# Deferring each chunk's window accumulation and attribute split by one stage, driven by a per-stage table

A Trainium2 kernel in raw Bass, reviewed for correctness before it was run.

## The reference

~~~python
import numpy as np
import jax
import jax.numpy as jnp
def _softmax(x, axis=-1):
    return jax.nn.softmax(x, axis=axis)
def _gelu(x):
    return jax.nn.gelu(x, approximate=True)
def _silu(x):
    return jax.nn.silu(x)
def _sigmoid(x):
    return jax.nn.sigmoid(x)
def _layernorm(x, axis=-1, eps=1e-05):
    m = jnp.mean(x, axis=axis, keepdims=True)
    v = jnp.var(x, axis=axis, keepdims=True)
    return (x - m) / jnp.sqrt(v + eps)
def _scatter_add(tgt, idx, src, axis=0):
    return tgt.at[idx].add(src)
def _segment_sum(src, seg, n):
    return jax.ops.segment_sum(src, seg, n)
kernel_name = 'mk_gnn_resnorm_d2_gnn_r8_fd6dff'
def setup_inputs(seed: int=0):
    np.random.seed(seed)
    _w = jnp.asarray
    def _rec_inputs():
        import jax
        import jax.numpy as jnp
        _gk = jax.random.key(seed)
        x = -0.0009044 + 1 * jax.random.normal(jax.random.fold_in(_gk, 1), (12500, 16), jnp.float32)
        src = jax.random.randint(jax.random.fold_in(_gk, 2), (400000,), 0, 12500, jnp.int32)
        dst = jax.random.randint(jax.random.fold_in(_gk, 3), (400000,), 0, 12500, jnp.int32)
        _o = jnp.argsort(dst, stable=True)
        src = src[_o]
        dst = dst[_o]
        edge_attr_16 = 0.000189758 + 1.00013 * jax.random.normal(jax.random.fold_in(_gk, 11), (400000, 16), jnp.float32)
        edge_attr_2 = jax.random.uniform(jax.random.fold_in(_gk, 12), (400000, 2), jnp.float32, 0.0, 1)
        return (x, src, dst, edge_attr_16, edge_attr_2)
    x, src, dst, edge_attr_16, edge_attr_2 = _rec_inputs()
    def _L0_gnn_setup():
        import jax, jax.numpy as jnp
        import numpy as np
        N_NODES = 12500
        N_EDGES = 400000
        N_CH = 16
        DT_MIN, DT_MAX = (0.01, 2.0)
        EPS = 1e-06
        key = jax.random.key(seed)
        k1, k2, k3 = jax.random.split(key, 3)
        u = jax.random.normal(k1, (N_NODES, N_CH), dtype=jnp.float32)
        edge_index = jax.random.randint(k2, (2, N_EDGES), 0, N_NODES, dtype=jnp.int64)
        edge_attr = jax.random.uniform(k3, (N_EDGES, 2), dtype=jnp.float32)
        dt = jnp.full((1,), 0.2, dtype=jnp.float32)
        g = jnp.full((1,), 9.81, dtype=jnp.float32)
        return {'u': u, 'edge_index': edge_index, 'edge_attr': edge_attr, 'dt': dt, 'g': g}
    _L0_gnn_all = _L0_gnn_setup()
    _L0_gnn_in = {k: v for k, v in _L0_gnn_all.items() if k in ('dt', 'g')}
    del _L0_gnn_all
    def _L1_gnn_setup():
        import jax, jax.numpy as jnp
        import numpy as np
        N_NODES = 12500
        N_EDGES = 400000
        D_FEAT = 16
        key = jax.random.key(seed)
        k1, k2, k3 = jax.random.split(key, 3)
        x = jax.random.normal(k1, (N_NODES, D_FEAT), dtype=jnp.float32)
        edge_index = jax.random.randint(k2, (2, N_EDGES), 0, N_NODES, dtype=jnp.int64)
        edge_attr = jax.random.normal(k3, (N_EDGES, D_FEAT), dtype=jnp.float32)
        return {'x': x, 'edge_index': edge_index, 'edge_attr': edge_attr}
    _L1_gnn_all = _L1_gnn_setup()
    _L1_gnn_in = {k: v for k, v in _L1_gnn_all.items() if k in ()}
    del _L1_gnn_all
    return {'x': x, 'src': src, 'dst': dst, 'edge_attr_16': edge_attr_16, 'edge_attr_2': edge_attr_2, 'L0_gnn_dt': _L0_gnn_in['dt'], 'L0_gnn_g': _L0_gnn_in['g']}
def reference(x, src, dst, edge_attr_16, edge_attr_2, L0_gnn_dt, L0_gnn_g):
    import jax
    import jax.numpy as jnp
    def _L0_gnn_ref(u, edge_index, edge_attr, dt, g):
        import jax, jax.numpy as jnp
        import numpy as np
        N_NODES = 12500
        N_EDGES = 400000
        N_CH = 16
        DT_MIN, DT_MAX = (0.01, 2.0)
        EPS = 1e-06
        src, dst = (edge_index[0], edge_index[1])
        N = u.shape[0]
        dx = jnp.maximum(edge_attr[:, 0], EPS)
        inv_dx = 1.0 / dx
        slope_e = edge_attr[:, 1] * inv_dx
        diff = (u[dst] - u[src]) * inv_dx[:, None]
        d1 = jax.ops.segment_sum(diff, dst, num_segments=N) - jax.ops.segment_sum(diff, src, num_segments=N)
        slope_edge = jnp.broadcast_to(slope_e[:, None], (slope_e.shape[0], u.shape[1]))
        S = jax.ops.segment_sum(slope_edge, dst, num_segments=N)
        dt_c = jnp.clip(dt, DT_MIN, DT_MAX)
        u_next = u - dt_c * (u * d1 + g * S)
        return u_next
    def _L1_gnn_ref(x, edge_index, edge_attr):
        import jax, jax.numpy as jnp
        import numpy as np
        N_NODES = 12500
        N_EDGES = 400000
        D_FEAT = 16
        nb_node = x.shape[0]
        dst = edge_index[1]
        sums = jax.ops.segment_sum(edge_attr, dst, num_segments=nb_node)
        counts = jax.ops.segment_sum(jnp.ones((edge_attr.shape[0],), dtype=edge_attr.dtype), dst, num_segments=nb_node)
        denom = jnp.where(counts > 0, counts, jnp.ones_like(counts))
        return sums / denom[:, None]
    edge_index = jnp.stack([src, dst])
    x = _layernorm(x + _L0_gnn_ref(x, edge_index, edge_attr_2, L0_gnn_dt, L0_gnn_g), axis=-1)
    x = _layernorm(x + _L1_gnn_ref(x, edge_index, edge_attr_16), axis=-1)
    return x
_drawn_inputs = setup_inputs
def setup_inputs(seed=0):
    import zlib
    import numpy as np
    out = dict(_drawn_inputs(seed))
    spreads = {}
    factors = {}
    for name, (base, spread) in spreads.items():
        noise = np.random.default_rng([zlib.crc32(name.encode()), seed]).standard_normal(out[name].shape)
        drawn = base * np.exp(spread * noise) if base else spread * noise
        out[name] = jnp.asarray(drawn.astype(out[name].dtype))
    for name, factor in factors.items():
        out[name] = (out[name] * factor).astype(out[name].dtype)
    return out
~~~

## The kernel before

This version passed the check below.

Parts that the change does not touch are left out, as marked.

~~~python
import concourse.bass as bass
from concourse import mybir
from contextlib import ExitStack
def gnn_kernel(nc, x, src, dst, edge_attr_16, edge_attr_2, dt_in, g_in, out):
    f32, bf16, f16, i32 = mybir.dt.float32, mybir.dt.bfloat16, mybir.dt.float16, mybir.dt.int32
    ALU = mybir.AluOpType
    ACT = mybir.ActivationFunctionType
    AX = mybir.AxisListType.X
    ds = bass.ds
    P = 128
    NODES, F = x.shape
    EDGES = src.shape[0]
    J = 25
    CH = P * J
    C = EDGES // CH
    assert C * CH == EDGES and C % 2 == 1 and C <= P and C >= 7
    LO = P // F
    HI = -(-NODES // LO)
    HB = -(-HI // 32) * 8
    HCOL = 4 * HB
    WIN = 112
    SPL = 3
    HLV = 2
    V = 2 * F + 2
    ONE = V - 1
    PADN = NODES + 140
    XR = 125
    XC = NODES // XR
    HT = -(-HI // P)
    FULLH = NODES // LO // P
    SIXTEENS = XR // 16 * 16
    RING, LEAD = 13, 12
    assert XR == C
    assert NODES <= 1 << 14 and WIN == 16 * 7
    EPS = 1e-5
    xparts_d = nc.dram_tensor("xparts_d", [PADN, SPL * F], bf16, kind="Internal").ap()
    rel_d = nc.dram_tensor("rel_d", [C, CH], f16, kind="Internal").ap()
# ... lines 38 to 42 left out
    with ctx:
        def sb(name, shape, dt):
            return ctx.enter_context(nc.sbuf_tensor(name, shape, dt))
        def pb(name, shape, dt):
            return ctx.enter_context(nc.psum_tensor(name, shape, dt))
        def sem(name):
            return ctx.enter_context(nc.semaphore(name))
# ... lines 50 to 69 left out
        SPREAD = J * HLV * LO * F
# ... lines 71 to 98 left out
        ones = sb("ones", [P, P], f32)
        zeros = sb("zeros", [P, P], bf16)
        lim = sb("lim", [P, 4], f32)
        more_i = sb("more_i", [P, 2], i32)
        more_f = sb("more_f", [P, 1], f32)
        base_diag = sb("base_diag", [P, P], f32)
        base_all = sb("base_all", [P, P], f32)
        base_tab = sb("base_tab", [1, P], i32)
        more_tab = sb("more_tab", [1, P], i32)
        gdt = sb("gdt", [P, 4], f32)
        ps_src = pb("ps_src", [P, 4, 512], f32)
        ps_x = pb("ps_x", [P, 3, 512], f32)
        ps_w = pb("ps_w", [P, 512], f32)
        PER = 10
        TPB = 512 * 4 // (P * 2)
        turned = ps_x[:, :, :].rearrange("p q n -> p (q n)").bitcast(bf16).rearrange("p (j e) -> p j e", e=P)
        turned_last = ps_w[:, 0:P // 2].bitcast(bf16)
        further_node = fin_mem[:, :].bitcast(bf16)[:, 0:J * P].rearrange("p (j e) -> p j e", e=P)
        x_rows = dst_sum[0:XR, 0:XC * F]
        x_rest = dst_sum[0:XR, XC * F:2 * XC * F].rearrange("p (n f) -> p n f", f=F)
        CLEAR = (2 * XC * F, 2 * XC * F + CH)
# ... lines 120 to 199 left out
        PAIRS = (C - 3) // 2
        def bc(ap, axis, n):
            u = ap.unsqueeze(axis)
            shape = list(u.shape)
            shape[axis] = n
            return u.to_broadcast(shape)
        def later(base, g, first):
            return nc.s_assert_within(base + (g - first + 1) * WIN, 0, NODES - 1,
                                      skip_runtime_bounds_check_because="windows are counted up to the one that holds the greatest dst")
        def further_span(eng, c):
            return nc.values_load_multi_w_load_instructions(more_tab[0:1, ds(c, 2)], engines=[eng.engine], min_val=0, max_val=C * (NODES // WIN))[1]
        def further_in(eng, span, body):
            first, last = span
            with eng.If(last > first):
                with eng.Fori(first, last) as g:
                    body(g, first)
        HALF = LO // 2
# ... lines 217 to 220 left out
        NF = HT * P
# ... lines 222 to 225 left out
        tmp_all = rest_v[:, HCOL + NF:HCOL + 2 * NF].rearrange("p (h m) -> p h m", h=HT)
        attr = dst_hots[:, :].bitcast(f32)[:, 0:NF].rearrange("p (h m) -> p h m", h=HT)
        known = nodes_mem[:, :].bitcast(f32)[:, 0:NF].rearrange("p (h m) -> p h m", h=HT)
        stat = big[:, HT * LO * V:HT * LO * V + 5 * HT * LO]
        H2 = HT // 2
        def stats(q, i=None):
            lo, hi = {None: (0, HT), 0: (0, H2), 1: (H2, HT)}[i]
            return stat[:, q * HT * LO + lo * LO:q * HT * LO + hi * LO]
        assert H2 <= 8 and HT - H2 <= 8
        TURN_AT, PART_AT = 2, 5
        TAIL = NODES * F - FULLH * P * P
        TROW, TCOL = TAIL // P, TAIL % P
        SUM_AT, ROWS_AT = 11, 0
        FIVES = J // 5
        EARLY = 3
        LATE_AT = {2: 1, 3: 1, 8: 2}
        PIECES = {0: ["x_of_dst"], 1: ["x_in", "attr_parts", "rel2", "dst_hot"], 2: ["dst_hot"], 3: ["dst_hot"], 4: ["dst_hot"], 5: ["dst_hot", "diff"],
                  6: ["pay", "lo"], 7: ["scale"], 9: ["scaled"], 10: ["left"], 11: ["parts"], 12: ["dst_rel"],
                  14: ["spread"], 15: ["spread"], 17: ["spread"], 18: ["spread"], 21: ["spread"], 22: ["spread", "slope"], 24: ["window", "attr_left"]}
        FIRST_PIECES = {0: ["dst_rel", "slope", "attr_left"]}
        SECOND_PIECES = {0: ["rel2"] + ["dst_hot"] * 5 + ["attr_parts", "dst_rel", "x_of_dst", "x_in", "lo", "diff", "pay", "scale", "scaled", "left", "parts", "slope"] +
                            ["spread"] * 6 + ["window", "attr_left"]}
        FIRST_HALF = ["dst_rel", "slope", "attr_left"]
        A_STEPS, B_STEPS = 2, 20
        NSTEP = A_STEPS + B_STEPS
        HOTS_FREE, HOTS_READY = 5, 2
        def slot(j):
            return j % RING
        @block.sync
        def _(sp):
            def load_src(c, b):
                sp.dma_start(src_i[:, b, :], src_v[ds(c, 1), :, :].rearrange("o p j -> (o p) j")).then_inc(src_loaded[b], 16)
            def load_dst(c, b):
                sp.dma_start(dst_i[:, b, :], dst_v[ds(c, 1), :, :].rearrange("o p j -> (o p) j")).then_inc(dst_loaded[b], 16)
            def load_a2(c, b):
                sp.dma_start(a2[:, b, :], a2_v[ds(c, 1), :, :].rearrange("o p j -> (o p) j")).then_inc(a2_loaded[b], 16)
            def load_a16(c, b):
                sp.dma_start(a16[:, b, :], a16_v[ds(c, 1), :, :].rearrange("o p j -> (o p) j")).then_inc(a16_loaded[b], 16)
            def load_rel(c):
                sp.dma_start(rel_all[:, :, :].rearrange("p j e -> p (j e)"), rel_d[ds(c, 1), :].to_broadcast([P, CH])).then_inc(rel_loaded, 16)
            def load_window(c):
                base = sp.value_load(base_tab[0:1, ds(c, 1)], min_val=0, max_val=NODES - 1)
                sp.dma_start(xwin[0:WIN, :], xparts_d[ds(base, WIN), :]).then_inc(win_loaded, 16)
            load_src(0, 0)
            dst_rows = dst.rearrange("(c e) -> c e", e=CH)
# ... lines 271 to 287 left out
            def reload_src(n, b):
                sp.wait_ge(pay_ready if isinstance(n, int) and n == 0 else lo_ready, n + 1)
                load_src(n + 2, b)
            def reload_edges(m, b):
# ... lines 292 to 335 left out
        def _(pool):
# ... lines 337 to 340 left out
            def gather(k, b, pace=None, first=None):
                pool.wait_ge(src_loaded[b], k * 16 + 16)
                pool.sem_inc(gather_begun, 1)
                for j in range(J):
# ... lines 345 to 347 left out
                    if first is not None and j % GROUP == 0 and first[j // GROUP] is not None:
                        pool.wait_ge(*first[j // GROUP])
                        pool.sem_inc(gather_begun, 1)
                    nc.gpsimd.indirect_dma_start(
                        x_src[:, b, j * F:(j + 1) * F], None, x[:, :],
                        bass.IndirectOffsetOnAxis(ap=src_i[:, b, j:j + 1], axis=0)).then_inc(gathered[b], 16)
            AHEAD, GROUP = 10, 5
# ... lines 355 to 361 left out
            nc.gpsimd.tensor_tensor(attr.rearrange("p h (l f) -> p (h l) f", f=F),
                                    sum_f.rearrange("p h l v -> p (h l) v")[:, :, F + 1:2 * F + 1],
                                    bc(stat[:, 2 * HT * LO:3 * HT * LO], 2, F), ALU.mult).then_inc(attr_ready, 1)
        @block.scalar
        def _(act):
# ... lines 367 to 375 left out
            act.wait_ge(zeros_ready, 1)
            act.dma_start(xparts_d[NODES:NODES + P, :], zeros[:, 0:SPL * F]).then_inc(xparts_stored, 16)
            act.dma_start(xparts_d[NODES + P:PADN, :], zeros[0:PADN - NODES - P, 0:SPL * F]).then_inc(xparts_stored, 16)
            act.wait_ge(xparts_ready, 1)
            act.dma_start(xparts_rows[0:SIXTEENS, :], split_rows[0:SIXTEENS, :]).then_inc(xparts_stored, 16)
            act.dma_start(xparts_rows[SIXTEENS:XR, :], split_rows[SIXTEENS:XR, :]).then_inc(xparts_stored, 16)
            nc.scalar.copy(dst_sum[:, 0:CLEAR[0]], zeros[:, 0:1].to_broadcast([P, CLEAR[0]])).then_inc(sums_clear, 1)
            nc.scalar.copy(dst_sum[:, CLEAR[1]:PADN], zeros[:, 0:1].to_broadcast([P, PADN - CLEAR[1]])).then_inc(sums_clear, 1)
            act.wait_ge(dst_max_ready, 1)
            nc.scalar.copy(dst_sum[:, CLEAR[0]:CLEAR[1]], zeros[:, 0:1].to_broadcast([P, CH])).then_inc(sums_clear, 1)
            def take_turned():
                for q in range(3):
                    nc.scalar.copy(further_node[0:WIN, q * TPB:(q + 1) * TPB, :], turned[0:WIN, q * TPB:(q + 1) * TPB, :])
                return nc.scalar.copy(further_node[0:WIN, J - 1, :], turned_last[0:WIN, :])
            def further_rows(n):
                base = act.value_load(base_tab[0:1, ds(n, 1)], min_val=0, max_val=NODES - 1)
                span = further_span(act, n)
                def more(g, first):
                    act.wait_ge(more_x, g + 1)
                    act.dma_start(xwin_more[0:WIN, :], xparts_d[ds(later(base, g, first), WIN), :]).then_inc(more_loaded, 16)
                    act.wait_ge(more_turned, g + 1)
                    take_turned().then_inc(more_evac, 1)
                further_in(act, span, more)
            def finish(n):
                further_rows(n)
                if isinstance(n, int) and n == 0:
                    act.wait_ge(lo_ready, 1)
                    nc.scalar.copy(lo_rows[:, :, :, :], bc(lo_hot[:, :, :], 3, F)).then_inc(lo_rows_ready, 1)
                act.wait_ge(pay_ready, n + 1)
                nc.scalar.copy(parts[:, :, 0, 0:F + 1], pay[:, :, :]).then_inc(part0_ready, 1)
                act.wait_ge(scaled_ready, n + 1)
                if not (isinstance(n, int) and n == 0):
                    act.wait_ge(spread_ready, n * FIVES)
                nc.scalar.copy(halves[:, :, 0, :], scaled[:, :, :]).then_inc(half0_ready, 1)
                act.wait_ge(left_ready, n + 1)
                nc.scalar.copy(parts[:, :, 1, 0:F + 1], left[:, :, 0:F + 1]).then_inc(part1_ready, 1)
                if not (isinstance(n, int) and n == 0):
                    act.wait_ge(lo_ready, n + 1)
                    nc.scalar.copy(lo_rows[:, :, :, :], bc(lo_hot[:, :, :], 3, F)).then_inc(lo_rows_ready, 1)
            def begin(m, k, b, first=False):
                act.wait_ge(a16_loaded[b], k * 16 + 16)
                if not first:
                    act.wait_ge(window_done, m)
                nc.scalar.copy(parts[:, :, 0, F + 1:2 * F + 1], a16[:, b, :].rearrange("p (j f) -> p j f", f=F)).then_inc(attr0_ready, 1)
                act.wait_ge(attr_left_ready, m + 1)
                nc.scalar.copy(parts[:, :, 1, F + 1:2 * F + 1], left[:, :, F + 1:2 * F + 1]).then_inc(attr1_ready, 1)
            def node_hot(m, b):
                act.wait_ge(rel_loaded, m * 16 + 16)
                if not (isinstance(m, int) and m == 0):
                    act.wait_ge(x_dst_ready, m)
                nc.scalar.activation(node_of_dst[:, :, :], rel_all[:, :, :], ACT.Abs, bias=row_neg[:, 0:1], scale=1.0).then_inc(node_diff_ready, 1)
                act.wait_ge(node_diff_ready, m + 1)
                nc.scalar.activation(node_of_dst[:, :, :], node_of_dst[:, :, :], ACT.Relu, bias=ones[:, 0:1], scale=-1.0).then_inc(node_hot_ready, 1)
            act.wait_ge(row_neg_ready, 1)
            node_hot(0, 0)
            begin(0, 0, 0, first=True)
            act.wait_ge(tables_ready, 1)
            act.wait_ge(xparts_stored, 64)
            act.wait_ge(rel_stored, 32)
            node_hot(1, 1)
            finish(0)
            node_hot(2, 0)
            begin(1, 0, 1)
            with act.Fori(0, PAIRS - 1) as i:
                for b in range(2):
                    finish(i * 2 + (b + 1))
                    node_hot(i * 2 + (b + 3), 1 - b)
                    begin(i * 2 + (b + 2), i + 1, b)
            finish(C - 4)
            node_hot(C - 2, 1)
            begin(C - 3, PAIRS, 0)
            finish(C - 3)
            node_hot(C - 1, 0)
            begin(C - 2, PAIRS, 1)
            finish(C - 2)
            begin(C - 1, PAIRS + 1, 0)
            finish(C - 1)
            act.wait_ge(src_done, 1)
            act.wait_ge(hi_hot_free, C * J + LEAD)
            for q in (0, 2):
                nc.scalar.copy(src_t[:, q * HB:(q + 1) * HB], ps_src[:, q, 0:HB]).then_inc(src_in[0], 1)
            def half(t, i):
                return t[:, 0:H2, :] if i == 0 else t[:, H2:HT, :]
            for n in range(2):
                for i in range(2):
                    act.wait_ge(centred, n * 2 + i + 1)
                    nc.scalar.activation(half(tmp_all, i), half(u_all, i), ACT.Square).then_inc(squared, 1)
                for i in range(2):
                    act.wait_ge(var_ready, n * 2 + i + 1)
                    nc.scalar.activation(stats(1, i), stats(0, i), ACT.Sqrt, scale=1.0 / F, bias=lim[:, 3:4]).then_inc(std_ready, 1)
        @block.tensor
        def _(pe):
            pe.wait_ge(tab_sum, 1)
            nc.tensor.matmul(ps_w[0:1, 0:C], lim[0:C, 0:1], ident[0:C, 0:C], start=True, stop=True)
            nc.tensor.matmul(ps_w[0:1, P:P + C + 1], more_f[0:C, :], before[0:C, 0:C + 1], start=True, stop=True)
            nc.tensor.matmul(ps_w[:, 2 * P:2 * P + C], ones[0:C, :], base_diag[0:C, 0:C], start=True, stop=True).then_inc(tab_sum, 1)
            pe.wait_ge(gi_done, 3)
            for q in range(4):
                nc.tensor.matmul(ps_src[:, q, 0:HB], zeros[:, :], col_h[:, q * HB:(q + 1) * HB], start=True, stop=False)
            def turn(hots):
                for j in range(J):
                    last = nc.tensor.transpose(turned[0:WIN, j, :] if j < 3 * TPB else turned_last[0:WIN, :], hots[:, j, :], ident_b[:, :])
                return last
            def take_row(nodes, window, j):
                return nc.tensor.matmul(ps_x[:, j // PER, (j % PER) * SPL * F:(j % PER + 1) * SPL * F],
                                        nodes[0:WIN, j, :], window, start=True, stop=True)
            def take_rows(nodes, window):
                for j in range(J):
                    last = take_row(nodes, window, j)
# ... lines 485 to 488 left out
            def sums(hots):
                for j in range(J):
                    last = take_sum(hots, j)
                return last
            def x_of_dst(m):
                pe.wait_ge(win_loaded, m * 16 + 16)
                pe.wait_ge(node_hot_ready, m + 1)
                take_rows(node_of_dst, xwin[0:WIN, :]).then_inc(x_dst_ready, 1)
            def further_rows(n):
                span = further_span(pe, n)
                def more(g, first):
                    pe.wait_ge(more_hot, g + 1)
                    turn(more_node).then_inc(more_turned, 1)
                    pe.wait_ge(more_loaded, g * 16 + 16)
                    pe.wait_ge(more_evac, g + 1)
# ... lines 504 to 557 left out
            def stage(c, finish, begin):
                if finish:
                    span = further_rows(c + 1)
                for j in range(J):
                    if j % 5 == 0:
                        pe.wait_ge(spread_ready, c * FIVES + (j // 5 + 1))
                    if j == SUM_AT and finish:
                        pe.wait_ge(dst_hot_ready, c + 2)
                        pe.wait_ge(parts_ready, c + 2)
                        pe.wait_ge(win_added, c + 1)
                    if j == ROWS_AT and begin:
                        pe.wait_ge(win_loaded, c * 16 + 48)
# ... lines 570 to 585 left out
            stage(C - 1, False, False)
            nc.tensor.matmul(ps_w[0:1, 0:1], ident[:, 0:1], ident[:, 0:1], start=True, stop=True).then_inc(src_done, 1)
            for h in range(HT):
                n = min(P, HCOL - h * P)
                q = (h * P + n - 1) // HB
                pe.wait_ge(src_in[0], q // 2 + 1)
                if q:
                    pe.wait_ge(src_in[1], (q + 1) // 2)
                nc.tensor.transpose(turned_src[0:n, h if h < H2 else h + 8 - H2, :], src_t[:, h * P:h * P + n], ident[:, :]).then_inc(fin_ps, 1)
        @block.vector
        def _(dve):
            v = nc.vector
            count = [0]
            def step(ins):
                count[0] += 1
                ins.then_inc(dve_step, 1)
            def settle(base=0):
                dve.wait_ge(dve_step, base + count[0])
            v.memset(zeros[:, :], 0.0).then_inc(zeros_ready, 1)
            step(v.memset(ones[:, :], 1.0))
            v.memset(top[:, :], 0.0).then_inc(hi_hot_free, LEAD)
            v.memset(x_fin[:, FULLH, :], 0.0).then_inc(x_fin_clear, 1)
            step(v.memset(lim[:, :], 0.0))
            v.memset(dx[:, :], 0.0).then_inc(more_x, 1)
            v.memset(w[:, :], 0.0).then_inc(more_a, 1)
            v.memset(more_rel[:, :], 0.0).then_inc(more_b, 1)
            step(v.memset(parts[:, :, :, :], 0.0))
            dve.wait_ge(gi_done, 3)
            step(v.tensor_copy(col_f[:, :], col_i[:, :]))
            step(v.tensor_copy(row_f[:, :], row_i[:, :]))
            v.tensor_scalar(row_neg[:, :], row_i[:, :], -1.0, None, ALU.mult).then_inc(row_neg_ready, 1)
            settle()
            step(v.memset(lim[:, 3:4], EPS))
# ... lines 619 to 625 left out
            dve.wait_ge(xpart0_ready, 1)
            v.tensor_tensor(x_rest, xr, x_split[:, :, 0, :], ALU.subtract).then_inc(xrest_ready, 1)
            dve.wait_ge(dst_all_loaded, 32)
            step(v.tensor_reduce(lim[0:C, 0:1], dst_all, AX, ALU.min))
            dve.wait_ge(xrest_ready, 1)
            dve.wait_ge(xpart1_ready, 1)
            v.tensor_tensor(x_split[:, :, 2, :], x_rest, x_split[:, :, 1, :], ALU.subtract).then_inc(xparts_ready, 1)
            settle()
            v.tensor_scalar(rel_split.rearrange("c (j p) -> c j p", p=P), dst_all.rearrange("c (p j) -> c j p", j=J),
                            lim[0:C, 0:1], None, ALU.subtract).then_inc(rel_ready, 1)
            v.tensor_reduce(lim[0:C, 1:2], dst_all, AX, ALU.max).then_inc(dst_max_ready, 1)
            dve.wait_ge(dst_max_ready, 1)
            step(v.tensor_tensor(more_i[0:C, 0:1], lim[0:C, 1:2], lim[0:C, 0:1], ALU.subtract))
# ... lines 639 to 644 left out
            step(v.tensor_single_scalar(more_i[0:C, 1:2], more_i[0:C, 0:1], 16, ALU.arith_shift_right))
            settle()
            v.tensor_copy(more_f[0:C, :], more_i[0:C, 1:2]).then_inc(tab_sum, 1)
            dve.wait_ge(tab_sum, 2)
            step(v.tensor_copy(base_tab[0:1, 0:C], ps_w[0:1, 0:C]))
            step(v.tensor_copy(more_tab[0:1, 0:C + 1], ps_w[0:1, P:P + C + 1]))
            settle()
            v.tensor_copy(base_all[:, 0:C], ps_w[:, 2 * P:2 * P + C]).then_inc(tables_ready, 1)
            dve.wait_ge(tables_ready, 1)
            start = count[0]
            def x_dst_add(out_t):
                for q in range(3):
                    n = min(PER, J - q * PER)
                    yield v.tensor_reduce(out_t[:, q * PER:q * PER + n, :],
                                          ps_x[:, q, 0:n * SPL * F].rearrange("p (j k f) -> p j f k", k=SPL, f=F), AX, ALU.add)
            done = {}
            def finish(n, k, b, piece, base_step):
                def settle_here(mark=None):
                    dve.wait_ge(dve_step, base_step + (count[0] if mark is None else done[mark]))
                if piece == "x_of_dst":
                    done["span"] = span = further_span(dve, n)
                    done["base"] = dve.value_load(base_tab[0:1, ds(n, 1)], min_val=0, max_val=NODES - 1)
                    dve.wait_ge(x_dst_ready, n + 1)
                    dve.wait_ge(dst_rel_ready, n + 1)
                    for ins in x_dst_add(x_dst):
                        step(ins)
                    step(v.tensor_scalar(more_rel[:, :], dst_rel[:, b, :], 0.0, None, ALU.add))
                    done["x"] = count[0]
                    def more(g, first):
                        settle_here()
                        dve.wait_ge(more_a, g * 5 + 1)
                        v.tensor_scalar(more_rel[:, :], more_rel[:, :], float(-WIN), None, ALU.add).then_inc(more_a, 1)
                        dve.wait_ge(more_a, g * 5 + 2)
                        v.tensor_tensor(more_node[:, :, :], bc(more_rel[:, :], 2, WIN), bc(col_f[:, 0:WIN], 1, J), ALU.is_equal).then_inc(more_hot, 1)
                        dve.wait_ge(more_x, g + 2)
                        for ins in x_dst_add(x_dst_more):
                            ins.then_inc(more_a, 1)
                        dve.wait_ge(more_a, g * 5 + 5)
                        v.tensor_tensor(x_dst[:, :, :], x_dst[:, :, :], x_dst_more[:, :, :], ALU.add).then_inc(more_a, 1)
                    further_in(dve, span, more)
                if piece == "attr_parts":
                    dve.wait_ge(attr_left_ready, n + 1)
                    dve.wait_ge(attr1_ready, n + 1)
                    v.tensor_tensor(parts[:, :, 2, F + 1:2 * F + 1], left[:, :, F + 1:2 * F + 1], parts[:, :, 1, F + 1:2 * F + 1], ALU.subtract)
                if piece == "lo":
# ... lines 690 to 694 left out
                    step(v.tensor_copy(hi_f[:, b, :], hi_i[:, :]))
                    v.tensor_tensor(lo_hot[:, :, :], bc(lo_i[:, :], 2, LO), bc(col_i[:, 0:LO], 1, J), ALU.is_equal).then_inc(lo_ready, 1)
                if piece == "x_in":
                    settle_here("x")
                    dve.wait_ge(more_a, done["span"][1] * 5 + 1)
                    dve.sem_inc(x_dst_added, 1)
                if piece == "diff":
# ... lines 702 to 704 left out
                if piece == "pay":
                    settle_here()
                    v.tensor_tensor(pay[:, :, 0:F], x_dst[:, :, :], bc(w[:, :], 2, F), ALU.mult).then_inc(pay_ready, 1)
                if piece == "scale":
                    dve.wait_ge(pay_ready, n + 1)
# ... lines 710 to 718 left out
                if piece == "scaled":
                    settle_here("unscale")
                    v.tensor_tensor(scaled[:, :, :], pay[:, :, 0:F], bc(unscale[:, :], 2, F), ALU.mult).then_inc(scaled_ready, 1)
                if piece == "left":
                    dve.wait_ge(part0_ready, n + 1)
                    v.tensor_tensor(left[:, :, 0:F + 1], pay[:, :, :], parts[:, :, 0, 0:F + 1], ALU.subtract).then_inc(left_ready, 1)
                if piece == "parts":
                    dve.wait_ge(scaled_ready, n + 1)
# ... lines 727 to 730 left out
                    dve.wait_ge(part1_ready, n + 1)
                    v.tensor_tensor(parts[:, :, 2, 0:F + 1], left[:, :, 0:F + 1], parts[:, :, 1, 0:F + 1], ALU.subtract).then_inc(parts_ready, 1)
                if piece == "rel2":
                    dve.wait_ge(dst_rel_ready, n + 1)
                    step(v.tensor_copy(dst_rel2[:, :, :], bc(dst_rel[:, b, :], 2, 2)))
                    done["rel2"] = count[0]
                if piece == "dst_hot":
# ... lines 738 to 740 left out
                    if at == 0:
                        settle_here("rel2")
                        if not (isinstance(n, int) and n == 0):
                            dve.wait_ge(win_sum_ready, n)
                    ins = v.tensor_tensor(dst_of_node[:, five, :].rearrange("p j (n t) -> p j n t", t=2),
                                          bc(col_h[:, 0:WIN].rearrange("p (n t) -> p n t", t=2), 1, 5),
# ... lines 747 to 749 left out
                    else:
                        step(ins)
                if piece == "spread":
                    at = done.setdefault(piece, 0)
                    done[piece] += 1
                    if at == 0:
                        settle_here("half1")
                        dve.wait_ge(lo_rows_ready, n + 1)
                    spread_half(n, at // 2, at % 2)
                if piece == "window":
                    span, base = done["span"], done["base"]
                    dve.wait_ge(win_sum_ready, n + 1)
                    if not (isinstance(n, int) and n == 0):
                        dve.wait_ge(win_added, n)
                    win = dst_sum[0:SPL * V, ds(base, WIN)]
                    v.tensor_tensor(win, win, ps_w[0:SPL * V, 0:WIN], ALU.add).then_inc(win_added, 1)
                    step(v.tensor_scalar(more_rel[:, :], dst_rel[:, b, :], 0.0, None, ALU.add))
                    def more(g, first):
                        settle_here()
                        dve.wait_ge(win_added, n + 1)
                        dve.wait_ge(more_b, g * 2 + 1)
                        v.tensor_scalar(more_rel[:, :], more_rel[:, :], float(-WIN), None, ALU.add).then_inc(more_b, 1)
                        dve.wait_ge(more_b, g * 2 + 2)
                        v.tensor_tensor(more_node[:, :, :], bc(more_rel[:, :], 2, WIN), bc(col_f[:, 0:WIN], 1, J), ALU.is_equal).then_inc(more_dhot, 1)
                        dve.wait_ge(more_sum, g + 1)
                        wn = dst_sum[0:SPL * V, ds(later(base, g, first), WIN)]
                        v.tensor_tensor(wn, wn, ps_w[0:SPL * V, 0:WIN], ALU.add).then_inc(more_b, 1)
                    further_in(dve, span, more)
                    dve.wait_ge(more_b, span[1] * 2 + 1)
                    dve.sem_inc(window_done, 1)
            def spread_half(n, five, q):
                if q == 0 and isinstance(n, int) and n == 0:
                    dve.wait_ge(xparts_stored, 64)
                elif q == 0:
                    dve.wait_ge(hi_hot_free, n * J + (five * 5 + 5 + LEAD - J))
                tiles = slice(five * 5, five * 5 + 5)
                ins = v.tensor_tensor(spread[:, tiles, q, :, :], lo_rows[:, tiles, :, :], bc(halves[:, tiles, q, :], 2, LO), ALU.mult)
                if q == HLV - 1:
                    ins.then_inc(spread_ready, 1)
            def begin(m, k, b, piece, base_step):
                if piece == "dst_rel":
                    dve.wait_ge(dst_loaded[b], k * 16 + 16)
                    v.tensor_scalar(dst_rel[:, b, :], dst_i[:, b, :], base_all[:, ds(m, 1)], None, ALU.subtract).then_inc(dst_rel_ready, 1)
                if piece == "slope":
                    dve.wait_ge(a2_loaded[b], k * 16 + 16)
                    step(v.tensor_scalar(dx[:, :], a2[:, b, 0:2 * J:2], 1e-6, None, ALU.max))
                    dve.wait_ge(dve_step, base_step + count[0])
                    step(v.reciprocal(w[:, :], dx[:, :]))
                    dve.wait_ge(dve_step, base_step + count[0])
                    v.tensor_tensor(pay[:, :, F], a2[:, b, 1:2 * J:2], w[:, :], ALU.mult).then_inc(slope_ready, 1)
                if piece == "attr_left":
                    dve.wait_ge(attr0_ready, m + 1)
                    v.tensor_tensor(left[:, :, F + 1:2 * F + 1], a16[:, b, :].rearrange("p (j f) -> p j f", f=F),
                                    parts[:, :, 0, F + 1:2 * F + 1], ALU.subtract).then_inc(attr_left_ready, 1)
            def one_hot(c, b, j):
                if j % HOTS_FREE == 0:
                    dve.wait_ge(hi_hot_free, c * J + j + min(HOTS_FREE, J - j))
                v.tensor_scalar(hi_hot[:, slot(j), :], col_h[:, :], hi_f[:, b, j:j + 1], scale[:, b, j:j + 1],
                                ALU.is_equal, ALU.mult).then_inc(hi_hot_ready, 1)
            def late(c, j):
                for _ in range(LATE_AT.get(j, 0)):
                    at = done.setdefault("late", 0)
                    done["late"] += 1
                    spread_half(c, EARLY + at // 2, at % 2)
            def stage(c, b, k_next, k_later, tiles, does_finish, does_begin, pieces=PIECES):
                base_step = start if not (does_finish or tiles) else start + A_STEPS + (c + 1) * NSTEP
                if tiles and not does_finish:
                    base_step = start + C * NSTEP
                count[0] = 0
                done.clear()
                if does_finish or tiles:
                    dve.wait_ge(dve_step, base_step)
                for j in range(J):
                    if tiles:
                        one_hot(c, b, j)
                        late(c, j)
                    for piece in pieces.get(j, []):
                        if piece in FIRST_HALF:
                            if does_begin:
                                begin(c + 2, k_later, b, piece, base_step)
                        elif does_finish:
                            finish(c + 1, k_next, 1 - b, piece, base_step)
                assert count[0] == (A_STEPS if does_begin else 0) + (B_STEPS if does_finish else 0), count
            stage(-2, 0, 0, 0, False, False, True, FIRST_PIECES)
            dve.wait_ge(sums_clear, 3)
            stage(-1, 1, 0, 0, False, True, True, SECOND_PIECES)
            with dve.Fori(0, PAIRS) as i:
                stage(i * 2, 0, i, i + 1, True, True, True)
                stage(i * 2 + 1, 1, i + 1, i + 1, True, True, True)
            stage(C - 3, 0, PAIRS, PAIRS + 1, True, True, True)
            stage(C - 2, 1, PAIRS + 1, 0, True, True, False)
            fin = [0]
            fin_base = start + C * NSTEP
            def fstep(ins):
                fin[0] += 1
                ins.then_inc(dve_step, 1)
            def fsettle():
                dve.wait_ge(dve_step, fin_base + fin[0])
            def op(ins):
                fstep(ins)
                fsettle()
            def part_sums(h):
                n = min(P, HCOL - h * P)
                dve.wait_ge(fin_dst, h + 1)
                for half in range(2):
                    last_add = v.tensor_reduce(sum_f[0:n, h, half * HALF:(half + 1) * HALF, :],
                                               fin_bank(h, half)[0:n, 0:HALF * SPL * V].rearrange("p (l k v) -> p l v k", k=SPL, v=V),
                                               AX, ALU.add)
                    fstep(last_add) if half == 0 else last_add.then_inc(fin_free, 1)
            dve.wait_ge(dve_step, fin_base)
            done.clear()
            for j in range(J):
                one_hot(C - 1, 0, j)
                late(C - 1, j)
                if j == 0:
                    dve.wait_ge(hi_hot_free, (C - 1) * J + LEAD)
                    fstep(v.memset(sum_f[:, HT - 1, :, :], 0.0))
                if j == PART_AT:
                    fsettle()
                if 0 <= j - PART_AT < HT:
                    part_sums(j - PART_AT)
            G = HT * LO
            nodes = lambda t: t.rearrange("p h (l f) -> p (h l) f", f=F)
            sums = sum_f.rearrange("p h l v -> p (h l) v")
            def blocks(t, i):
# ... lines 875 to 893 left out
            for i in range(2):
                dve.wait_ge(fin_ps, H2 if i == 0 else HT)
                got = turned_src[:, 0:H2, :] if i == 0 else turned_src[:, 8:8 + HT - H2, :]
                op(v.scalar_tensor_tensor(blocks(tmp_all, i), nodes(got), gdt[:, 2:3], blocks(x_fin, i), ALU.mult, ALU.mult))
                op(v.tensor_tensor(blocks(u_all, i), blocks(known, i), blocks(tmp_all, i), ALU.add))
            for n in range(2):
# ... lines 900 to 903 left out
                for i in range(2):
                    op(v.tensor_reduce(stats(3, i), blocks(u_all, i), AX, ALU.add))
                    op(v.tensor_scalar(stats(3, i), stats(3, i), 1.0 / F, None, ALU.mult))
                    v.tensor_tensor(blocks(u_all, i), blocks(u_all, i), bc(stats(3, i), 2, F), ALU.subtract).then_inc(centred, 1)
                for i in range(2):
                    dve.wait_ge(squared, n * 2 + i + 1)
                    v.tensor_reduce(stats(0, i), blocks(tmp_all, i), AX, ALU.add).then_inc(var_ready, 1)
                for i in range(2):
                    dve.wait_ge(std_ready, n * 2 + i + 1)
                    op(v.reciprocal(stats(4, i), stats(1, i)))
                    ins = v.tensor_tensor(blocks(u_all, i), blocks(u_all, i), bc(stats(4, i), 2, F), ALU.mult)
                    op(ins) if n == 0 else ins.then_inc(out_ready, 1)
_INS = ['x', 'src', 'dst', 'edge_attr_16', 'edge_attr_2', 'L0_gnn_dt', 'L0_gnn_g']
def kernel(**inputs):
# ... lines 918 to 923 left out
    for name in _INS:
        a = _np.ascontiguousarray(inputs[name])
        arrays[f"in_{name}_dram"] = a
        args.append(nc.dram_tensor(f"in_{name}_dram", a.shape, _mybir.dt.from_np(a.dtype), kind="ExternalInput").ap())
    out = nc.dram_tensor("out_0_dram", inputs['x'].shape, _mybir.dt.float32, kind="ExternalOutput").ap()
# ... lines 929 to 932 left out
~~~

## The change

The add of a chunk's segment-sum window from `ps_w` into `dst_sum` moves from the end of the stage that computes it into the next stage, so VectorE need not wait for TensorE's last sums at a stage boundary. The attribute split moves with it, and the pieces of a stage are spread over new tile positions. A small table, `stage_tab`, holds for each stage the window bounds of the previous and current chunk and the previous chunk's base, so VectorE fetches all four with one multi-value load. The last chunk's window is added at the start of the final stage, before `dst_sum` is transposed.

~~~diff
--- before.py
+++ after.py
@@ -104,8 +104,9 @@
         base_diag = sb("base_diag", [P, P], f32)
         base_all = sb("base_all", [P, P], f32)
         base_tab = sb("base_tab", [1, P], i32)
         more_tab = sb("more_tab", [1, P], i32)
+        stage_tab = sb("stage_tab", [1, (C + 1) * 4], i32)
         gdt = sb("gdt", [P, 4], f32)
         ps_src = pb("ps_src", [P, 4, 512], f32)
         ps_x = pb("ps_x", [P, 3, 512], f32)
         ps_w = pb("ps_w", [P, 512], f32)
@@ -231,24 +232,24 @@
         def stats(q, i=None):
             lo, hi = {None: (0, HT), 0: (0, H2), 1: (H2, HT)}[i]
             return stat[:, q * HT * LO + lo * LO:q * HT * LO + hi * LO]
         assert H2 <= 8 and HT - H2 <= 8
-        TURN_AT, PART_AT = 2, 5
+        TURN_AT, PART_AT = 3, 7
         TAIL = NODES * F - FULLH * P * P
         TROW, TCOL = TAIL // P, TAIL % P
-        SUM_AT, ROWS_AT = 11, 0
+        SUM_AT, ROWS_AT = 14, 0
         FIVES = J // 5
         EARLY = 3
         LATE_AT = {2: 1, 3: 1, 8: 2}
-        PIECES = {0: ["x_of_dst"], 1: ["x_in", "attr_parts", "rel2", "dst_hot"], 2: ["dst_hot"], 3: ["dst_hot"], 4: ["dst_hot"], 5: ["dst_hot", "diff"],
-                  6: ["pay", "lo"], 7: ["scale"], 9: ["scaled"], 10: ["left"], 11: ["parts"], 12: ["dst_rel"],
-                  14: ["spread"], 15: ["spread"], 17: ["spread"], 18: ["spread"], 21: ["spread"], 22: ["spread", "slope"], 24: ["window", "attr_left"]}
-        FIRST_PIECES = {0: ["dst_rel", "slope", "attr_left"]}
-        SECOND_PIECES = {0: ["rel2"] + ["dst_hot"] * 5 + ["attr_parts", "dst_rel", "x_of_dst", "x_in", "lo", "diff", "pay", "scale", "scaled", "left", "parts", "slope"] +
-                            ["spread"] * 6 + ["window", "attr_left"]}
-        FIRST_HALF = ["dst_rel", "slope", "attr_left"]
-        A_STEPS, B_STEPS = 2, 20
-        NSTEP = A_STEPS + B_STEPS
+        PIECES = {0: ["x_of_dst"], 1: ["x_in", "rel2"], 4: ["diff"], 5: ["pay"], 6: ["lo"], 7: ["window"], 9: ["attr_left", "dst_hot"],
+                  10: ["scale", "dst_hot"], 11: ["scaled", "dst_hot"], 12: ["left", "dst_hot", "attr_parts"], 13: ["parts", "dst_hot"], 14: ["dst_rel"],
+                  15: ["spread"], 16: ["spread"], 18: ["spread"], 19: ["spread"], 22: ["spread"], 23: ["spread"], 24: ["slope"]}
+        FIRST_PIECES = {0: ["dst_rel", "slope"]}
+        SECOND_PIECES = {0: ["attr_left", "rel2"] + ["dst_hot"] * 5 + ["attr_parts", "dst_rel", "x_of_dst", "x_in", "lo", "diff", "pay", "scale", "scaled", "left", "parts",
+                            "slope"] + ["spread"] * 6}
+        FIRST_HALF = ["dst_rel", "slope"]
+        A_STEPS, B_STEPS, W_STEPS = 2, 19, 1
+        NSTEP = A_STEPS + B_STEPS + W_STEPS
         HOTS_FREE, HOTS_READY = 5, 2
         def slot(j):
             return j % RING
         @block.sync
@@ -395,10 +396,12 @@
                     act.dma_start(xwin_more[0:WIN, :], xparts_d[ds(later(base, g, first), WIN), :]).then_inc(more_loaded, 16)
                     act.wait_ge(more_turned, g + 1)
                     take_turned().then_inc(more_evac, 1)
                 further_in(act, span, more)
-            def finish(n):
+            def finish(n, k, b, first=False):
                 further_rows(n)
+                if not first:
+                    attr_parts(n, k, b)
                 if isinstance(n, int) and n == 0:
                     act.wait_ge(lo_ready, 1)
                     nc.scalar.copy(lo_rows[:, :, :, :], bc(lo_hot[:, :, :], 3, F)).then_inc(lo_rows_ready, 1)
                 act.wait_ge(pay_ready, n + 1)
@@ -411,9 +414,9 @@
                 nc.scalar.copy(parts[:, :, 1, 0:F + 1], left[:, :, 0:F + 1]).then_inc(part1_ready, 1)
                 if not (isinstance(n, int) and n == 0):
                     act.wait_ge(lo_ready, n + 1)
                     nc.scalar.copy(lo_rows[:, :, :, :], bc(lo_hot[:, :, :], 3, F)).then_inc(lo_rows_ready, 1)
-            def begin(m, k, b, first=False):
+            def attr_parts(m, k, b, first=False):
                 act.wait_ge(a16_loaded[b], k * 16 + 16)
                 if not first:
                     act.wait_ge(window_done, m)
                 nc.scalar.copy(parts[:, :, 0, F + 1:2 * F + 1], a16[:, b, :].rearrange("p (j f) -> p j f", f=F)).then_inc(attr0_ready, 1)
@@ -427,30 +430,25 @@
                 act.wait_ge(node_diff_ready, m + 1)
                 nc.scalar.activation(node_of_dst[:, :, :], node_of_dst[:, :, :], ACT.Relu, bias=ones[:, 0:1], scale=-1.0).then_inc(node_hot_ready, 1)
             act.wait_ge(row_neg_ready, 1)
             node_hot(0, 0)
-            begin(0, 0, 0, first=True)
+            attr_parts(0, 0, 0, first=True)
             act.wait_ge(tables_ready, 1)
             act.wait_ge(xparts_stored, 64)
             act.wait_ge(rel_stored, 32)
             node_hot(1, 1)
-            finish(0)
+            finish(0, 0, 0, first=True)
             node_hot(2, 0)
-            begin(1, 0, 1)
             with act.Fori(0, PAIRS - 1) as i:
                 for b in range(2):
-                    finish(i * 2 + (b + 1))
+                    finish(i * 2 + (b + 1), i + b, 1 - b)
                     node_hot(i * 2 + (b + 3), 1 - b)
-                    begin(i * 2 + (b + 2), i + 1, b)
-            finish(C - 4)
+            finish(C - 4, PAIRS - 1, 1)
             node_hot(C - 2, 1)
-            begin(C - 3, PAIRS, 0)
-            finish(C - 3)
+            finish(C - 3, PAIRS, 0)
             node_hot(C - 1, 0)
-            begin(C - 2, PAIRS, 1)
-            finish(C - 2)
-            begin(C - 1, PAIRS + 1, 0)
-            finish(C - 1)
+            finish(C - 2, PAIRS, 1)
+            finish(C - 1, PAIRS + 1, 0)
             act.wait_ge(src_done, 1)
             act.wait_ge(hi_hot_free, C * J + LEAD)
             for q in (0, 2):
                 nc.scalar.copy(src_t[:, q * HB:(q + 1) * HB], ps_src[:, q, 0:HB]).then_inc(src_in[0], 1)
@@ -605,8 +603,9 @@
             step(v.memset(ones[:, :], 1.0))
             v.memset(top[:, :], 0.0).then_inc(hi_hot_free, LEAD)
             v.memset(x_fin[:, FULLH, :], 0.0).then_inc(x_fin_clear, 1)
             step(v.memset(lim[:, :], 0.0))
+            step(v.memset(stage_tab[:, :], 0))
             v.memset(dx[:, :], 0.0).then_inc(more_x, 1)
             v.memset(w[:, :], 0.0).then_inc(more_a, 1)
             v.memset(more_rel[:, :], 0.0).then_inc(more_b, 1)
             step(v.memset(parts[:, :, :, :], 0.0))
@@ -650,21 +649,33 @@
             step(v.tensor_copy(more_tab[0:1, 0:C + 1], ps_w[0:1, P:P + C + 1]))
             settle()
             v.tensor_copy(base_all[:, 0:C], ps_w[:, 2 * P:2 * P + C]).then_inc(tables_ready, 1)
             dve.wait_ge(tables_ready, 1)
+            by_stage = stage_tab[:, :].rearrange("o (s q) -> o q s", q=4)
+            step(v.tensor_copy(by_stage[:, 0, 1:C + 1], more_tab[0:1, 0:C]))
+            step(v.tensor_copy(by_stage[:, 1, 0:C + 1], more_tab[0:1, 0:C + 1]))
+            step(v.tensor_copy(by_stage[:, 2, 0:C], more_tab[0:1, 1:C + 1]))
+            step(v.tensor_copy(by_stage[:, 3, 1:C + 1], base_tab[0:1, 0:C]))
+            settle()
             start = count[0]
             def x_dst_add(out_t):
                 for q in range(3):
                     n = min(PER, J - q * PER)
                     yield v.tensor_reduce(out_t[:, q * PER:q * PER + n, :],
                                           ps_x[:, q, 0:n * SPL * F].rearrange("p (j k f) -> p j f k", k=SPL, f=F), AX, ALU.add)
             done = {}
+            def load_stage(s):
+                before_last, last, after, base = nc.values_load_multi_w_load_instructions(
+                    stage_tab[0:1, ds(s * 4, 4)], engines=[dve.engine], min_val=0, max_val=max(C * (NODES // WIN), NODES - 1))[1]
+                done["window"] = (before_last, last)
+                done["span"] = (last, after)
+                done["base"] = base
             def finish(n, k, b, piece, base_step):
                 def settle_here(mark=None):
                     dve.wait_ge(dve_step, base_step + (count[0] if mark is None else done[mark]))
                 if piece == "x_of_dst":
-                    done["span"] = span = further_span(dve, n)
-                    done["base"] = dve.value_load(base_tab[0:1, ds(n, 1)], min_val=0, max_val=NODES - 1)
+                    load_stage(n)
+                    span = done["span"]
                     dve.wait_ge(x_dst_ready, n + 1)
                     dve.wait_ge(dst_rel_ready, n + 1)
                     for ins in x_dst_add(x_dst):
                         step(ins)
@@ -755,29 +766,37 @@
                     if at == 0:
                         settle_here("half1")
                         dve.wait_ge(lo_rows_ready, n + 1)
                     spread_half(n, at // 2, at % 2)
-                if piece == "window":
-                    span, base = done["span"], done["base"]
-                    dve.wait_ge(win_sum_ready, n + 1)
-                    if not (isinstance(n, int) and n == 0):
-                        dve.wait_ge(win_added, n)
-                    win = dst_sum[0:SPL * V, ds(base, WIN)]
-                    v.tensor_tensor(win, win, ps_w[0:SPL * V, 0:WIN], ALU.add).then_inc(win_added, 1)
-                    step(v.tensor_scalar(more_rel[:, :], dst_rel[:, b, :], 0.0, None, ALU.add))
-                    def more(g, first):
-                        settle_here()
-                        dve.wait_ge(win_added, n + 1)
-                        dve.wait_ge(more_b, g * 2 + 1)
-                        v.tensor_scalar(more_rel[:, :], more_rel[:, :], float(-WIN), None, ALU.add).then_inc(more_b, 1)
-                        dve.wait_ge(more_b, g * 2 + 2)
-                        v.tensor_tensor(more_node[:, :, :], bc(more_rel[:, :], 2, WIN), bc(col_f[:, 0:WIN], 1, J), ALU.is_equal).then_inc(more_dhot, 1)
-                        dve.wait_ge(more_sum, g + 1)
-                        wn = dst_sum[0:SPL * V, ds(later(base, g, first), WIN)]
-                        v.tensor_tensor(wn, wn, ps_w[0:SPL * V, 0:WIN], ALU.add).then_inc(more_b, 1)
-                    further_in(dve, span, more)
-                    dve.wait_ge(more_b, span[1] * 2 + 1)
-                    dve.sem_inc(window_done, 1)
+                if piece == "attr_left":
+                    attr_left(n, b)
+            def attr_left(m, b):
+                dve.wait_ge(attr0_ready, m + 1)
+                v.tensor_tensor(left[:, :, F + 1:2 * F + 1], a16[:, b, :].rearrange("p (j f) -> p j f", f=F),
+                                parts[:, :, 0, F + 1:2 * F + 1], ALU.subtract).then_inc(attr_left_ready, 1)
+            def add_window(n, b, base_step):
+                span = done["window"]
+                base = nc.s_assert_within(done["base"], 0, NODES - 1,
+                                          skip_runtime_bounds_check_because="it is the least dst of a chunk")
+                dve.wait_ge(win_sum_ready, n + 1)
+                if not (isinstance(n, int) and n == 0):
+                    dve.wait_ge(win_added, n)
+                win = dst_sum[0:SPL * V, ds(base, WIN)]
+                v.tensor_tensor(win, win, ps_w[0:SPL * V, 0:WIN], ALU.add).then_inc(win_added, 1)
+                step(v.tensor_scalar(more_rel[:, :], dst_rel[:, b, :], 0.0, None, ALU.add))
+                def more(g, first):
+                    dve.wait_ge(dve_step, base_step + count[0])
+                    dve.wait_ge(win_added, n + 1)
+                    dve.wait_ge(more_b, g * 2 + 1)
+                    v.tensor_scalar(more_rel[:, :], more_rel[:, :], float(-WIN), None, ALU.add).then_inc(more_b, 1)
+                    dve.wait_ge(more_b, g * 2 + 2)
+                    v.tensor_tensor(more_node[:, :, :], bc(more_rel[:, :], 2, WIN), bc(col_f[:, 0:WIN], 1, J), ALU.is_equal).then_inc(more_dhot, 1)
+                    dve.wait_ge(more_sum, g + 1)
+                    wn = dst_sum[0:SPL * V, ds(later(base, g, first), WIN)]
+                    v.tensor_tensor(wn, wn, ps_w[0:SPL * V, 0:WIN], ALU.add).then_inc(more_b, 1)
+                further_in(dve, span, more)
+                dve.wait_ge(more_b, span[1] * 2 + 1)
+                dve.sem_inc(window_done, 1)
             def spread_half(n, five, q):
                 if q == 0 and isinstance(n, int) and n == 0:
                     dve.wait_ge(xparts_stored, 64)
                 elif q == 0:
@@ -796,12 +815,8 @@
                     dve.wait_ge(dve_step, base_step + count[0])
                     step(v.reciprocal(w[:, :], dx[:, :]))
                     dve.wait_ge(dve_step, base_step + count[0])
                     v.tensor_tensor(pay[:, :, F], a2[:, b, 1:2 * J:2], w[:, :], ALU.mult).then_inc(slope_ready, 1)
-                if piece == "attr_left":
-                    dve.wait_ge(attr0_ready, m + 1)
-                    v.tensor_tensor(left[:, :, F + 1:2 * F + 1], a16[:, b, :].rearrange("p (j f) -> p j f", f=F),
-                                    parts[:, :, 0, F + 1:2 * F + 1], ALU.subtract).then_inc(attr_left_ready, 1)
             def one_hot(c, b, j):
                 if j % HOTS_FREE == 0:
                     dve.wait_ge(hi_hot_free, c * J + j + min(HOTS_FREE, J - j))
                 v.tensor_scalar(hi_hot[:, slot(j), :], col_h[:, :], hi_f[:, b, j:j + 1], scale[:, b, j:j + 1],
@@ -810,37 +825,37 @@
                 for _ in range(LATE_AT.get(j, 0)):
                     at = done.setdefault("late", 0)
                     done["late"] += 1
                     spread_half(c, EARLY + at // 2, at % 2)
-            def stage(c, b, k_next, k_later, tiles, does_finish, does_begin, pieces=PIECES):
-                base_step = start if not (does_finish or tiles) else start + A_STEPS + (c + 1) * NSTEP
-                if tiles and not does_finish:
-                    base_step = start + C * NSTEP
+            def steps_before(c):
+                return start + A_STEPS + (A_STEPS + B_STEPS) + c * NSTEP
+            def stage(c, b, k_next, k_later, tiles, does_begin, base_step, pieces=PIECES):
                 count[0] = 0
                 done.clear()
-                if does_finish or tiles:
-                    dve.wait_ge(dve_step, base_step)
+                dve.wait_ge(dve_step, base_step)
                 for j in range(J):
                     if tiles:
                         one_hot(c, b, j)
                         late(c, j)
                     for piece in pieces.get(j, []):
                         if piece in FIRST_HALF:
                             if does_begin:
                                 begin(c + 2, k_later, b, piece, base_step)
-                        elif does_finish:
+                        elif piece == "window":
+                            add_window(c, b, base_step)
+                        else:
                             finish(c + 1, k_next, 1 - b, piece, base_step)
-                assert count[0] == (A_STEPS if does_begin else 0) + (B_STEPS if does_finish else 0), count
-            stage(-2, 0, 0, 0, False, False, True, FIRST_PIECES)
+            stage(-2, 0, 0, 0, False, True, start, FIRST_PIECES)
             dve.wait_ge(sums_clear, 3)
-            stage(-1, 1, 0, 0, False, True, True, SECOND_PIECES)
+            stage(-1, 1, 0, 0, False, True, start + A_STEPS, SECOND_PIECES)
             with dve.Fori(0, PAIRS) as i:
-                stage(i * 2, 0, i, i + 1, True, True, True)
-                stage(i * 2 + 1, 1, i + 1, i + 1, True, True, True)
-            stage(C - 3, 0, PAIRS, PAIRS + 1, True, True, True)
-            stage(C - 2, 1, PAIRS + 1, 0, True, True, False)
+                stage(i * 2, 0, i, i + 1, True, True, steps_before(i * 2))
+                assert count[0] == NSTEP, count
+                stage(i * 2 + 1, 1, i + 1, i + 1, True, True, steps_before(i * 2 + 1))
+            stage(C - 3, 0, PAIRS, PAIRS + 1, True, True, steps_before(C - 3))
+            stage(C - 2, 1, PAIRS + 1, 0, True, False, steps_before(C - 2))
             fin = [0]
-            fin_base = start + C * NSTEP
+            fin_base = steps_before(C - 1) - A_STEPS
             def fstep(ins):
                 fin[0] += 1
                 ins.then_inc(dve_step, 1)
             def fsettle():
@@ -857,12 +872,16 @@
                                                AX, ALU.add)
                     fstep(last_add) if half == 0 else last_add.then_inc(fin_free, 1)
             dve.wait_ge(dve_step, fin_base)
             done.clear()
+            count[0] = 0
             for j in range(J):
                 one_hot(C - 1, 0, j)
                 late(C - 1, j)
                 if j == 0:
+                    load_stage(C)
+                    add_window(C - 1, 0, fin_base)
+                    fin[0] = count[0]
                     dve.wait_ge(hi_hot_free, (C - 1) * J + LEAD)
                     fstep(v.memset(sum_f[:, HT - 1, :, :], 0.0))
                 if j == PART_AT:
                     fsettle()
~~~

## The check

The check is the build for the chip, then a run in the instruction-level simulator with its race detector on. The run must end, and the outputs must be finite and agree with the reference within bounds. The ways it can end:

A. it passes
B. a data race: two accesses to the same memory (SBUF, PSUM or DRAM) that nothing orders, a PSUM bank conflict among them
C. a semaphore race: a wait that different increments can meet, or an increment or clear that is not ordered with a wait and can change what the wait sees
D. deadlock or hang: instructions wait on each other for ever, whether the build finds the cycle, the simulator stops, or the run times out
E. NaN or inf turns up in an output or on the way
F. wrong values: finite, but they differ from the reference by more than the check allows
G. a read of memory that was never written or still holds another tile's data, or an access out of bounds
H. the build refuses the kernel: no space, an operand or instruction that the hardware rules do not allow, or a check of the builder such as low-precision accumulation
I. the chip stops the program with an error

## The review, before the run

**Window sum in `ps_w` (highest risk).** TensorE writes it for chunk c+1 from tile 14 of stage c. VectorE now reads chunk c's sum at tile 7 of stage c.
- TensorE's `pe.wait_ge(win_added, c + 1)` at `SUM_AT` used to be trivially true and now carries the ordering. The add at tile 7 supplies exactly that count.
- VectorE waits `win_sum_ready, n + 1`, which comes from TensorE's stage c-1.
- The closing `src_done` matmul into `ps_w` follows one-hots issued after the tail's `add_window(C - 1, ...)`.

**`parts`.** `pay` of chunk n (tile 5) now precedes window n-1 (tile 7), so through the window's wait `pay_ready` no longer proves the old sums are finished. ScalarE is still safe: `finish` runs `attr_parts(n, k, b)` first, and its `act.wait_ge(window_done, m)` precedes both the attribute copy and the part-0 copy. VectorE's own writes to `parts` come at tiles 12 and 13.

**`dst_rel`.** Window c reads buffer b at tile 7. `dst_rel` of chunk c+2 overwrites it at tile 14. The wait on `unscale` at tile 11 covers the reader's step.

**`more_rel`.** It is written at tiles 0 and 7, with the full settle in `pay` (tile 5) between them.

**Step counts.** Stage -2 gives 2, stage -1 gives 21, stages 0 to 122 give 22 each, and stage 123 gives 20. The sum is 2749. `fin_base - start` is 2 + 21 + 124·22 − 2 = 2749. The tail sets `fin[0] = count[0]` = 1 after its window step.

**Table.** Entry s holds `more_tab[s-1]`, `more_tab[s]`, `more_tab[s+1]`, `base_tab[s-1]`. Stage c loads s = c+1, which gives chunk c's window and base and chunk c+1's span. Entry C ends at 504, the table's size. The memset and the four copies are settled before use. The base is narrowed to 12499, and 12499 + 112 = 12611 fits in `PADN` = 12640.

**ScalarE indices.** `finish(i*2+(b+1), i+b, 1-b)` gives chunk 2i+1 as (i, buffer 1) and chunk 2i+2 as (i+1, buffer 0). The tail uses (60,1), (61,0), (61,1), (62,0) for chunks 121 to 124. All equal n//2 and n%2.

**Cycles.** `attr_left` at tile 9 needs `attr0_ready`, which needs `window_done` from tile 7. Up to tile 9, VectorE's own `hi_hot_free` waits need only TensorE's previous stage: `one_hot` at tile 5 asks `hi_hot_free` for cJ+10, and the late spread at tile 8 asks for cJ+12, with 12 given in advance. So a sync queue waiting on the later `attr_left_ready` should not close a cycle. ScalarE still runs `node_hot(c+3)` before the attribute copies of c+2, as before. In the tail, TensorE turns block h at tile h+3 and VectorE reduces it at tile h+7. The last block falls at tile 19 of 25.

**Other reuse.** From chunk 1 on, `src_i` reload still follows `lo`, which follows `diff` and `pay`; for chunk 0 it waits on `pay_ready`, and `pay` follows `lo` and `diff`. `lo_rows` is rewritten only after `left_ready` (tile 12), past the last late spread at tile 8. `slope` overwrites `w` and the slope column of `pay` only at tile 24.

**Least trusted: the further-window path and TensorE code not shown.** `turned_last` aliases `ps_w`, and further rows of chunk c+1 would now run before window c is added. VectorE would also wait for rows that TensorE may reach only after the previous chunk's further sums. That needs a chunk whose dst range reaches 112. A chunk holds 3200 sorted edges at 32 per node, so about 100 nodes with a spread near 1.8. All spans should be empty and the branch is not taken.

The unseen code must also spread 25 sums over 11 tiles instead of 14; a fixed two per tile would leave three undone. `stage_tab` adds 2016 bytes per partition to an SBUF layout that already aliases heavily.

Numerics are unchanged: the same additions in the same order.

Chances: A 66%, B 7%, C 2%, D 12%, E 1%, F 4%, G 1%, H 6%, I 1%.

Forecast: A

## The result

The version passed the check. It also gave the right result on a Trainium2 chip.

## Why

The change lets VectorE add chunk c's window at tile 7 of stage c instead of at the end of the stage that computed it. On the path taken when every further-window span is empty, the reuses of a buffer or bank traced below that the old order protected are protected again, by a counted wait or by the place of the moved code.

**`ps_w`.** In code order TensorE writes chunk c's sums in stage c-1. VectorE reads them in `add_window` after `dve.wait_ge(win_sum_ready, n + 1)`. TensorE puts chunk c+1's sums over them in stage c after `pe.wait_ge(win_added, c + 1)` at `SUM_AT`. That wait used to name an add of the stage before; now it names one of the same stage, and it is the direct proof that the add is complete. It is not the only wait behind the add: `pe.wait_ge(parts_ready, c + 2)` at the same tile is met by VectorE's `parts` piece at tile 13, which follows the add of tile 7 in VectorE's queue.

**No cycle there.** From stage 1 on, when chunk c+1's further span is empty, VectorE reaches tile 7 needing at most `hi_hot_free` = cJ+10, and 12 of those are given in advance. So from stage 1 on it needs nothing from TensorE's stage c to deliver the count TensorE waits for.

**`parts`.** `pay` of chunk n is now at tile 5, before the window of n-1, so the window's wait no longer lets `pay_ready` show that TensorE has finished with `parts`. ScalarE's `finish` calls `attr_parts(n, k, b)` first, and its `act.wait_ge(window_done, m)` stands ahead of both copies. With the call after the `part0_ready` copy and a further span that is not empty, that copy could overwrite operands of further sums still running.

**`dst_rel`.** Chunk c's copy is read at tile 7 and its buffer is rewritten at tile 14. Between them `settle_here("unscale")` covers the reader's step. A window piece placed after tile 14 would have read chunk c+2's values.

**`stage_tab`.** Entry s holds `more_tab[s-1]`, `more_tab[s]`, `more_tab[s+1]` and `base_tab[s-1]`. Stage c loads s = c+1, which is chunk c's window and chunk c+1's span. The four copies leave holes in entries 0 and C. `v.memset(stage_tab[:, :], 0)` fills them; without it `load_stage` would read unwritten words. A shift by one in the `base_tab` copy would add windows at another chunk's base; a shift in a `more_tab` copy could go unseen while every span is empty.

**Step counts.** The steps are 2, then 21, then 123 stages of 22, then 20: 2749 in all, equal to `steps_before(C - 1) - A_STEPS` less `start`. In the tail, `count[0] = 0` and `fin[0] = count[0]` go together. Without the reset, 20 stale steps would be counted and a later `fsettle` would never be met. Without the second line, each `fsettle` would pass one step early.

**Tail.** The last window is added at tile 0, ahead of the turning of `dst_sum`, and `TURN_AT` and `PART_AT` move to 3 and 7. What orders TensorE's turn after that add is among the lines left out.

**What the evidence does not settle.** The further-window branch was not exercised if the arithmetic is right. A chunk of 3200 sorted edges covers about 100 nodes with a spread near 1.8, below the 112 of a window. If it were taken for chunk c+1, TensorE's `turn` would write `turned_last`, which lies in `ps_w`, after `more_hot` at tile 0. Chunk c's window is added only at tile 7. VectorE meanwhile waits at tile 0 on `more_x`, which depends on that same turn. From the shown lines the first 64 words of each row would be overwritten. This is not run, and no slip-variant named above was run either.

## On a chip

This version also gave the right result on a Trainium2 chip. The Trainium skill's PSUM page says two engines touching one bank and quadrant together raise an error on hardware, so `ps_w` needs an order between TensorE and VectorE, such as the `win_sum_ready` and `win_added` waits give, at whatever speed the engines run. If the further-window branch was not taken, as the estimate above says, neither the simulator pass nor the chip run says anything about dst ranges wide enough to take it.

## The review in hindsight

The forecast was right. The step that decided it was seeing that two reuses had lost the protection that the window's old place gave and finding a wait for each: `pe.wait_ge(win_added, c + 1)` "used to be trivially true and now carries the ordering", and `pay_ready` "no longer proves the old sums are finished" through the window's wait, covered by `attr_parts` standing first in ScalarE's `finish`. The step sum of 2749 against `fin_base` settled the `dve_step` counts with numbers, and the `hi_hot_free` figures spoke against a cycle at tile 7. The words on `win_added` are too strong: the wait on `parts_ready` at the same tile is met by VectorE at tile 13, after the add in its queue.

A larger flaw is in the further-window paragraph. It named the alias of `turned_last` with `ps_w` and the new order, and a possible wait between the two further paths, but on the alias it stopped at "would now run before window c is added". The shown lines allow more: `turn` follows directly on `more_hot`, and VectorE cannot reach tile 7 until that turn has been used. So a wait put there for chunk c's `win_added` count would deadlock whenever the branch is taken. The branch is unsafe for wide ranges, not merely untrusted. The estimate of about 100 nodes per chunk correctly kept this out of the forecast.

## What to carry to other kernels

When a consumer moves into the next stage, list what its old place ordered by accident, and find for each the wait that now does the work; a wait that was always met before may become a needed guard, so see also which other waits at that point already follow the moved consumer. Then recount the step totals through prologue, loop and tail, including counters carried into the tail. Check separately any branch the test data never takes, for a scratch area that shares a bank with the value now kept longer: a passing run says nothing about it.
